# A change to a kernel

A Trainium2 kernel in raw Bass. Each change is traced through the code before it is run; then its result is given, and at the end why.

## The inputs

The reference program's inputs, by name, type and shape:

~~~text
x: float32 [3125, 128]
src: int32 [50000]
dst: int32 [50000]
edge_weight1: float32 [50000, 1]
L1_gnn_W: float32 [128, 128]
L1_gnn_att_src: float32 [4, 32]
L1_gnn_att_dst: float32 [4, 32]
L1_gnn_bias: float32 [128]
L1_gnn_gamma: float32 [128]
L1_gnn_beta: float32 [128]
L2_gnn_W_in: float32 [128, 128]
L2_gnn_b_in: float32 [128]
L2_gnn_Wq: float32 [2, 128, 128]
L2_gnn_bq: float32 [2, 128]
L2_gnn_Wk: float32 [2, 128, 128]
L2_gnn_bk: float32 [2, 128]
L2_gnn_Wv: float32 [2, 128, 128]
L2_gnn_bv: float32 [2, 128]
L2_gnn_We: float32 [2, 1, 128]
L2_gnn_Wskip: float32 [2, 128, 128]
L2_gnn_bskip: float32 [2, 128]
L2_gnn_Wbeta: float32 [2, 384, 1]
L2_gnn_bn_gamma: float32 [2, 128]
L2_gnn_bn_beta: float32 [2, 128]
L3_gnn_Wn: float32 [128, 128]
L3_gnn_bn: float32 [128]
L3_gnn_WQ: float32 [4, 128, 128]
L3_gnn_bQ: float32 [4, 128]
L3_gnn_WK: float32 [4, 128, 128]
L3_gnn_bK: float32 [4, 128]
L3_gnn_WV: float32 [4, 128, 128]
L3_gnn_bV: float32 [4, 128]
L3_gnn_WO: float32 [4, 128, 128]
L3_gnn_bO: float32 [4, 128]
L3_gnn_ln_g: float32 [4, 128]
L3_gnn_ln_b: float32 [4, 128]
L3_gnn_Wout: float32 [128, 128]
L3_gnn_bout: float32 [128]
~~~

## The kernel

This version passes the check below. Parts that the changes do not touch are left out, as marked.

~~~python
from contextlib import ExitStack
import concourse.bass as bass
from concourse import mybir
ALU = mybir.AluOpType
ACT = mybir.ActivationFunctionType
X = mybir.AxisListType.X
F32 = mybir.dt.float32
I32 = mybir.dt.int32
BF16 = mybir.dt.bfloat16
U8 = mybir.dt.uint8
P = 128
D = 128
HEADS = 4
RANKS = 4
RING = 4
RECORDS = 8
GROUP = 5
L1_LAYERS, L2_LAYERS, L3_LAYERS = 1, 2, 4
STEPS = 16
MASKED = 1e30
UNSET = -1e29
EPS_BALL = 1e-7
EPS_LN = 1e-5
SLOT = 16
NULL_KEY = 4095
RANK_VECTOR_TILES = 12
LN_VECTOR_TILES = 15
class Count:
    def __init__(self, sem, base=0):
        self.sem, self.base, self.n = sem, base, 0
    def did(self, instruction, by=1):
        instruction.then_inc(self.sem, by)
        self.n += by
        return self.n
    def need(self, engine, mark):
        if isinstance(self.base, int) and self.base + mark == 0:
            return
        engine.wait_ge(self.sem, self.base + mark)
def spread(ap, axis, n):
    shape = list(ap.shape)
    return ap.unsqueeze(axis).to_broadcast(shape[:axis] + [n] + shape[axis:])
def program(nc, a, out):
    N = a["x"].shape[0]
    E = a["src"].shape[0]
    T = -(-N // P)
    NP = T * P
    LAST = N - (T - 1) * P
    GROUPS = T // GROUP
    EC = 8 * -(-E // (8 * P))
    EROWS = P * EC
    CHUNK = EC // 14
    IC = -(-(E // RANKS + T + E // (RANKS * P) + 3 * RECORDS) // P)
    ITEMS = P * IC
    C = D // HEADS
    EF = E % EC
    EL = E // EC
    assert T % GROUP == 0 and GROUPS % 2 == 1 and EC % 14 == 0 and EL == P - 1 and NP < 4096 and E > RANKS
    with ExitStack() as ctx:
        def sb(name, shape, dt=F32):
            return ctx.enter_context(nc.sbuf_tensor(name, shape, dt))
        def sem(name):
            return ctx.enter_context(nc.semaphore(name))
        edge_rows = nc.dram_tensor("edge_rows", [EROWS, 2 * RANKS], F32).ap()
        key_row = nc.dram_tensor("key_row", [T, P], F32).ap()
        ranked = nc.dram_tensor("ranked", [NP, 4], I32).ap()
        tile_of_item = nc.dram_tensor("tile_of_item", [P, IC], U8).ap()
        group_of_step = nc.dram_tensor("group_of_step", [P, IC], U8).ap()
        step_items = nc.dram_tensor("step_items", [ITEMS, 8], I32).ap()
        slots = nc.dram_tensor("slots", [ITEMS, P, SLOT], F32).ap()
        row_width = [132, 132] + [256] * (L2_LAYERS + L3_LAYERS)
        tables = [nc.dram_tensor(f"table{n}", [NP, w], F32).ap() for n, w in enumerate(row_width)]
        x_all = sb("x_all", [P, T, D])
        h_all = sb("h_all", [P, T, D])
        stage = sb("stage", [P, T * 512])
        acc = sb("acc", [P, T * HEADS * (C + 2)])
        ta = sb("ta", [P, T, D])
        tb = sb("tb", [P, T, D])
        rows = sb("rows", [P, RING, RANKS, 256])
        prod = sb("prod", [P, RANKS, D])
        pv = sb("pv", [P, RING, RANKS, HEADS * (C + 2)])
        slot = sb("slot", [P, RING, SLOT])
        sources = sb("sources", [P, RING, RANKS])
        ident = sb("ident", [P, P])
        onesf = sb("onesf", [P, P])
        tile_row = sb("tile_row", [1, ITEMS], U8)
        counts = sb("counts", [1, 4], I32)
        node_id = sb("node_id", [P, T], I32)
        node_start = sb("node_start", [P, T])
        node_deg = sb("node_deg", [P, T])
        x_id = sb("x_id", [P, T], I32)
        run_max = sb("run_max", [P, T, HEADS])
        qe = sb("qe", [P, T, HEADS])
        s = sb("s", [P, RANKS + 1, HEADS])
        s_w = sb("s_w", [P, RANKS, HEADS])
        mx = sb("mx", [P, HEADS])
        new_max = sb("new_max", [P, HEADS])
        dif = sb("dif", [P, RING, RANKS + 1, HEADS])
        alpha = sb("alpha", [P, RING, HEADS])
        htile = sb("htile", [P, 2, GROUP * D])
        hT = sb("hT", [P, 2, GROUP * D])
        sm = sb("sm", [P, 12, T])
        eps_ln = sb("eps_ln", [P, 1])
        ln_stats = sb("ln_stats", [P, T, 6])
        ln_mv = sb("ln_mv", [P, T, 2])
        left = sb("left", [P, T])
        n_blk = sb("n_blk", [1, 4, T])
        n_blk_i = sb("n_blk_i", [1, 2, T], I32)
        maxT = sb("maxT", [T, 1])
        per_tile = sb("per_tile", [P, 4, T])
        step_grid = sb("step_grid", [P, T])
        item_i = sb("item_i", [P, IC], I32)
        item_f = sb("item_f", [P, IC])
        tile_f = sb("tile_f", [P, IC])
        tile_u = sb("tile_u", [P, IC], U8)
        group_u = sb("group_u", [P, IC], U8)
        step_b = sb("step_b", [P, IC])
        step_off = ta[:, :, :].rearrange("p t d -> p (t d)")[:, 0:2 * IC * GROUP].rearrange("p (k n) -> p k n", k=2)
        step_off_i = tb[:, :, :].rearrange("p t d -> p (t d)")[:, 0:IC * 8].bitcast(I32).rearrange("p (i k) -> p i k", k=8)
        big = stage[:, 0:IC * T]
        big2 = stage[:, IC * T:2 * IC * T]
        group_row = acc[:, :].bitcast(U8)[0:1, 0:ITEMS]
        ps = ctx.enter_context(nc.psum_tensor("ps", [P, 8, 512], F32))
        w = {}
        vec = {}
        weight_parts = [("L1", [a["L1_gnn_W"]]), ("Win", [a["L2_gnn_W_in"]]), ("Wn", [a["L3_gnn_Wn"]]),
                        ("Wout", [a["L3_gnn_Wout"]])]
        vector_parts = [("att_src", [a["L1_gnn_att_src"].rearrange("h c -> (h c)")]),
                        ("att_dst", [a["L1_gnn_att_dst"].rearrange("h c -> (h c)")]),
                        ("L1_bias", [a["L1_gnn_bias"]]), ("L1_gamma", [a["L1_gnn_gamma"]]),
                        ("L1_beta", [a["L1_gnn_beta"]]), ("bin", [a["L2_gnn_b_in"]]),
                        ("bn", [a["L3_gnn_bn"]]), ("bout", [a["L3_gnn_bout"]])]
        for l in range(L2_LAYERS):
            vector_parts.append((f"We_{l}", [a["L2_gnn_We"][l, 0]]))
        for name, parts in weight_parts:
            w[name] = sb("w_" + name, [P, sum(p.shape[1] for p in parts)])
        for name, parts in vector_parts:
            vec[name] = sb("v_" + name, [P, sum(p.shape[0] for p in parts)])
        w_in = sb("w_in", [P, 4 * D])
        b_in = sb("b_in", [P, 4 * D])
        w_out = sb("w_out", [P, D])
        v_out = sb("v_out", [P, 3 * D])
        v_gate = sb("v_gate", [P, L2_LAYERS, 5 * D])
        def into_layer(weights, biases):
            return [(w_in[:, k * D:(k + 1) * D], p) for k, p in enumerate(weights)] + [
                (b_in[:, k * D:(k + 1) * D], p.partition_broadcast(P)) for k, p in enumerate(biases)]
        def into_L2(l):
            return into_layer([a[f"L2_gnn_W{k}"][l] for k in ("k", "v", "q", "skip")],
                              [a[f"L2_gnn_b{k}"][l] for k in ("k", "v", "q", "skip")])
        def into_L3(l):
            return into_layer([a[f"L3_gnn_W{k}"][l] for k in ("K", "V", "Q")],
                              [a[f"L3_gnn_b{k}"][l] for k in ("K", "V", "Q")])
        def out_of_L2(l):
            return [(v_gate[:, l, 0:3 * D], a["L2_gnn_Wbeta"][l].rearrange("k o -> (k o)").partition_broadcast(P)),
                    (v_gate[:, l, 3 * D:4 * D], a["L2_gnn_bn_gamma"][l].partition_broadcast(P)),
                    (v_gate[:, l, 4 * D:5 * D], a["L2_gnn_bn_beta"][l].partition_broadcast(P))]
        def out_of_L3(l):
            return [(w_out[:, :], a["L3_gnn_WO"][l])] + [
                (v_out[:, k * D:(k + 1) * D], a[f"L3_gnn_{n}"][l].partition_broadcast(P))
                for k, n in enumerate(("bO", "ln_g", "ln_b"))]
# ... lines 160 to 172 left out
        stats_did = sem("stats_did")
        record_stored = [sem(f"record_stored{j}") for j in range(RECORDS)]
        record_gathered = [sem(f"record_gathered{j}") for j in range(RECORDS)]
        scan_slots_in = [sem(f"scan_slots_in{j}") for j in range(2)]
        scan_gathered = [[sem(f"scan_gathered{j}_{r}") for r in range(RANKS)] for j in range(2)]
        h_copied = sem("h_copied")
        scan_did, scan_free, scan_slots_free = sem("scan_did"), sem("scan_free"), sem("scan_slots_free")
        record_did = sem("record_did")
# ... lines 181 to 186 left out
        V, A, G, Q = nc.vector, nc.scalar, nc.gpsimd, nc.sync
        def vec_op(ins):
            vector_did.need(V, vector_did.did(ins))
        def act_op(ins):
            scalar_did.need(A, scalar_did.did(ins))
        def tiles(engine, quad):
            word = engine.value_load(tile_row.bitcast(I32)[0:1, bass.ds(quad, 1)], min_val=0, max_val=0x7FFFFFFF)
            return [engine.snap((word >> (8 * j)) & 31).with_bounds(min_val=0, max_val=T - 1) for j in range(4)]
# ... lines 195 to 204 left out
        def scratch(n, dt=F32):
            size = n if dt in (F32, I32) else -(-n // 2)
            v = stage[:, at[0]:at[0] + size]
            at[0] += size + size % 2
            return v if dt == F32 else v.bitcast(dt)
# ... lines 210 to 239 left out
            def _(pool):
                pool_did.did(G.memset(src_e, 0))
                pool_did.did(G.memset(w_e, 0.0))
                pool_did.did(G.memset(dst_e, NULL_KEY))
                pool_did.did(G.iota(iota_i[:, :], [[1, P]], 0, 0))
                pool_did.did(G.iota(part_i[:, :], [[0, 1]], 0, 1))
                pool_did.did(G.memset(onesf[:, :], 1.0))
            @block.vector
            def _(dve):
                pool_did.need(dve, 6)
                vec_op(V.tensor_copy(iota_f[:, :], iota_i[:, :]))
                vec_op(V.tensor_copy(iota_b[:, :], iota_i[:, :]))
                vec_op(V.tensor_copy(part_f[:, :], part_i[:, :]))
                vec_op(V.tensor_scalar(ident[:, :], iota_f[:, :], part_f[:, 0:1], None, ALU.is_equal))
                vec_op(V.tensor_scalar(below[:, :], iota_f[:, :], part_f[:, 0:1], None, ALU.is_gt))
                vec_op(V.tensor_scalar(part_f[:, 0:1], part_f[:, 0:1], float(LAST), None, ALU.is_lt))
                vec_op(V.tensor_scalar(valid[:, :], onesf[:, :], part_f[:, 0:1], None, ALU.mult))
                vec_op(V.memset(eps_ln[:, :], EPS_LN))
                vec_op(V.memset(zero_b, 0.0))
# ... lines 259 to 277 left out
            def _(pe):
                nc.tensor.matmul(hist, zero_b, zero_b[:, 0:T], start=True, stop=False,
                                 skip_group_check=True).then_inc(hots_used, 2)
                with pe.Fori(0, EC // CHUNK // 2) as q:
                    for b in range(2):
                        pe.wait_ge(hots_ready, 4 * q + 2 * b + 2)
                        for c in range(CHUNK):
                            mm = nc.tensor.matmul(hist, lo_hot[b][:, c, :], hi_hot[b][:, c, :],
                                                  start=False, stop=False, skip_group_check=True)
                        mm.then_inc(hots_used, 1)
                tensor_did.did(nc.tensor.matmul(hist, zero_b, zero_b[:, 0:T], start=False, stop=True,
                                                skip_group_check=True))
            @block.gpsimd
            def _(pool):
                for k in range(RANKS):
                    pool_did.did(G.tensor_copy(ebs.bitcast(I32)[:, :, k], src_e[:, k:k + EC]))
                    pool_did.did(G.tensor_copy(ebs[:, :, RANKS + k], w_e[:, k:k + EC]))
            @block.sync
            def _(sp):
                pool_did.need(sp, pool_did.n)
                stored.did(sp.dma_start(edge_rows.rearrange("(p e) k -> p (e k)", p=P),
                                        ebs.rearrange("p e k -> p (e k)")), 16)
                stored.need(sp, stored.n)
        key = sm[:, 2, :]
        pos = sm[:, 3, :]
        n_rev = sm[:, 4, :]
        pos_i = sb("pos_i", [P, T], I32)
        n_i = sb("n_i", [P, T], I32)
        rec = sb("rec", [P, T, 4], I32)
        keyT = sb("keyT", [T, P])
        with nc.Block() as block:
            @block.gpsimd
            def _(pool):
                pool_did.did(G.iota(n_i[:, :], [[P, T]], 0, 1))
            @block.vector
            def _(dve):
                vec_op(V.tensor_copy(cnt, hist))
                pool_did.need(dve, pool_did.n)
                vec_op(V.tensor_copy(n_rev, n_i[:, :]))
                vec_op(V.tensor_scalar(n_rev, n_rev, -1.0, 4095.0, ALU.mult, ALU.add))
                vec_op(V.tensor_scalar(key, cnt, 4095.0, 4096.0, ALU.min, ALU.mult))
                vec_op(V.tensor_tensor(key, key, n_rev, ALU.add))
            @block.tensor
            def _(pe):
                vector_did.need(pe, vector_did.n)
                nc.tensor.matmul(ps[:, 1, 0:T], below[:, :], cnt, start=True, stop=True)
                nc.tensor.matmul(ps[:, 2, 0:T], onesf[:, :], cnt, start=True, stop=True)
                tensor_did.did(nc.tensor.transpose(ps[0:T, 3, 0:P], key, ident[:, :]))
            @block.scalar
            def _(act):
                tensor_did.need(act, tensor_did.n)
                scalar_did.did(A.copy(keyT[:, :], ps[0:T, 3, 0:P]))
            @block.sync
            def _(sp):
                scalar_did.need(sp, scalar_did.n)
                stored.did(sp.dma_start(key_row, keyT[:, :]), 16)
                stored.need(sp, stored.n)
                loaded.did(sp.dma_start(flat(ta[:, :, :]), key_row.rearrange("t p -> (t p)").partition_broadcast(P)), 16)
                loaded.need(sp, loaded.n)
        keys_ready = vector_did.n + 9
        with nc.Block() as block:
            @block.vector
            def _(dve):
                vec_op(V.tensor_copy(sm[:, 5, :], ps[:, 2, 0:T]))
                vec_op(V.tensor_tensor_scan(sm[:, 6, :], onesf[:, 0:T], sm[:, 5, :], 0.0, ALU.mult, ALU.add))
                vec_op(V.tensor_tensor(start, sm[:, 6, :], sm[:, 5, :], ALU.subtract))
                vec_op(V.tensor_tensor(start, start, ps[:, 1, 0:T], ALU.add))
                vec_op(V.tensor_copy(rec[:, :, 0], n_i[:, :]))
                vec_op(V.tensor_copy(rec[:, :, 1], start))
                vec_op(V.tensor_copy(rec[:, :, 2], cnt))
                vec_op(V.memset(rec[:, :, 3], 0))
                vec_op(V.tensor_scalar(sm[:, 5, :], key, -1.0, None, ALU.mult))
                for t in range(RANK_VECTOR_TILES):
                    vec_op(V.tensor_scalar(flat(tb[:, :, :]), flat(ta[:, :, :]), key[:, t:t + 1], 0.0,
                                           ALU.is_gt, ALU.add, accum_out=pos[:, t:t + 1]))
                    vec_op(V.tensor_copy(pos_i[:, t:t + 1], pos[:, t:t + 1]))
                scalar_did.need(dve, scalar_did.n + T - RANK_VECTOR_TILES)
                rest = slice(RANK_VECTOR_TILES, T)
                vec_op(V.tensor_scalar(pos[:, rest], pos[:, rest], float(NP - 1), 0.5, ALU.add, ALU.mult))
                vec_op(V.tensor_copy(pos_i[:, rest], pos[:, rest]))
            @block.scalar
            def _(act):
                vector_did.need(act, keys_ready)
                for t in range(RANK_VECTOR_TILES, T):
                    act_op(A.activation(flat(h_all[:, :, :]), flat(ta[:, :, :]), ACT.Sign, bias=sm[:, 5, t:t + 1],
                                        accum_out=pos[:, t:t + 1]))
            @block.gpsimd
            def _(pool):
                for t in range(T):
                    vector_did.need(pool, min(keys_ready + 2 * t + 2, vector_did.n))
                    scattered.did(G.indirect_dma_start(
                        out=ranked, out_offset=bass.IndirectOffsetOnAxis(ap=pos_i[:, t:t + 1], axis=0),
                        in_=rec[:, t, :], in_offset=None), 16)
            @block.sync
            def _(sp):
                scattered.need(sp, scattered.n)
                loaded.did(sp.dma_start(rec[:, :, :], ranked.rearrange("(t p) c -> p t c", p=P)), 16)
                loaded.need(sp, loaded.n)
        def vector_block(*steps):
            with nc.Block() as block:
                @block.vector
                def _(dve):
                    for step in steps:
                        vec_op(step())
        def load_and_wait(*copies):
            with nc.Block() as block:
                @block.sync
                def _(sp):
                    for dst, src in copies:
                        loaded.did(sp.dma_start(dst, src), 16)
                    loaded.need(sp, loaded.n)
        vector_block(
            lambda: V.tensor_scalar(x_id[:, :], rec[:, :, 0], float(N - 1), None, ALU.min),
            lambda: V.tensor_copy(node_id[:, :], rec[:, :, 0]),
            lambda: V.tensor_copy(node_start[:, :], rec[:, :, 1]),
            lambda: V.tensor_copy(node_deg[:, :], rec[:, :, 2]),
            lambda: V.tensor_copy(left[:, :], rec[:, :, 2]))
        with nc.Block() as block:
            @block.tensor
            def _(pe):
                tensor_did.did(nc.tensor.transpose(ps[0:T, 0, 0:P], node_deg[:, :], ident[:, :]))
            @block.vector
            def _(dve):
                tensor_did.need(dve, tensor_did.n)
                vec_op(V.tensor_reduce(maxT[:, :], ps[0:T, 0, 0:P], X, ALU.max))
        with nc.Block() as block:
            @block.tensor
            def _(pe):
                tensor_did.did(nc.tensor.transpose(ps[0:1, 1, 0:T], maxT[:, :], ident[0:T, 0:T]))
            @block.vector
            def _(dve):
                tensor_did.need(dve, tensor_did.n)
                row = lambda k: n_blk[:, k, :]
                vec_op(V.tensor_scalar(row(0), ps[0:1, 1, 0:T], float(RANKS - 1), None, ALU.add))
                vec_op(V.tensor_copy(n_blk_i[:, 0, :], row(0)))
                vec_op(V.tensor_scalar(n_blk_i[:, 1, :], n_blk_i[:, 0, :], 2, None, ALU.arith_shift_right))
                vec_op(V.tensor_copy(row(0), n_blk_i[:, 1, :]))
                vec_op(V.tensor_tensor_scan(row(2), onesf[0:1, 0:T], row(0), 0.0, ALU.mult, ALU.add))
                vec_op(V.tensor_tensor(row(1), row(2), row(0), ALU.subtract))
                vec_op(V.memset(row(3), 0.0))
                vec_op(V.tensor_reduce(n_blk[:, 3, 0:GROUPS], row(0).rearrange("p (g k) -> p g k", k=GROUP), X, ALU.max))
                vec_op(V.tensor_tensor_scan(n_blk[:, 3, GROUPS:2 * GROUPS], onesf[0:1, 0:GROUPS],
                                            n_blk[:, 3, 0:GROUPS], 0.0, ALU.mult, ALU.add))
                vec_op(V.tensor_copy(n_blk_i[:, 0, 0:1], n_blk[:, 2, T - 1:T]))
                vec_op(V.tensor_scalar(n_blk_i[:, 0, 1:2], n_blk[:, 2, T - 1:T], float(RING - 1), None, ALU.add))
                vec_op(V.tensor_scalar(n_blk_i[:, 0, 2:3], n_blk[:, 3, 2 * GROUPS - 1:2 * GROUPS], 1.0, None, ALU.add))
                vec_op(V.tensor_scalar(counts[:, 0:1], n_blk_i[:, 0, 1:2], 2, None, ALU.arith_shift_right))
                vec_op(V.tensor_scalar(counts[:, 1:2], n_blk_i[:, 0, 0:1], 3, None, ALU.arith_shift_right))
                vec_op(V.tensor_scalar(counts[:, 0:1], counts[:, 0:1], 2.0, None, ALU.max))
                vec_op(V.tensor_scalar(counts[:, 1:2], counts[:, 1:2], 1.0, None, ALU.add))
                vec_op(V.tensor_scalar(counts[:, 2:3], n_blk_i[:, 0, 2:3], 1, None, ALU.arith_shift_right))
                vec_op(V.tensor_scalar(counts[:, 2:3], counts[:, 2:3], 2.0, None, ALU.max))
                vec_op(V.tensor_scalar(counts[:, 3:4], counts[:, 2:3], -1.0, None, ALU.add))
            @block.gpsimd
            def _(pool):
                pool_did.did(G.iota(item_i[:, :], [[1, IC]], 0, IC))
        with nc.Block() as block:
            @block.tensor
            def _(pe):
                tensor_did.did(nc.tensor.matmul(ps[:, 2, 0:4 * T], onesf[0:1, :], n_blk[:, :, :].rearrange("p k t -> p (k t)"),
                                                start=True, stop=True))
            @block.vector
            def _(dve):
                tensor_did.need(dve, tensor_did.n)
                vec_op(V.tensor_copy(per_tile[:, :, :].rearrange("p k t -> p (k t)"), ps[:, 2, 0:4 * T]))
                vec_op(V.tensor_copy(item_f[:, :], item_i[:, :]))
                blocks, before, upto = per_tile[:, 0, :], per_tile[:, 1, :], per_tile[:, 2, :]
                g_blocks, g_upto = per_tile[:, 3, 0:GROUPS], per_tile[:, 3, GROUPS:2 * GROUPS]
                all_items = per_tile[:, 2, T - 1:T]
                by_tile = big.rearrange("p (i t) -> p i t", t=T)
                by_group = big2[:, 0:IC * GROUPS].rearrange("p (i g) -> p i g", g=GROUPS)
                by_both = big.rearrange("p (i k g) -> p i k g", k=GROUP, g=GROUPS)
                vec_op(V.tensor_tensor(by_tile, spread(item_f[:, :], 2, T), spread(upto, 1, IC), ALU.is_ge))
                vec_op(V.tensor_reduce(tile_f[:, :], by_tile, X, ALU.add))
                vec_op(V.tensor_scalar(tile_f[:, :], tile_f[:, :], float(T - 1), None, ALU.min))
                vec_op(V.tensor_copy(tile_u[:, :], tile_f[:, :]))
                vec_op(V.tensor_tensor(by_group, spread(item_f[:, :], 2, GROUPS), spread(g_upto, 1, IC), ALU.is_ge))
                vec_op(V.tensor_reduce(tile_f[:, :], by_group, X, ALU.add))
                vec_op(V.tensor_scalar(tile_f[:, :], tile_f[:, :], float(GROUPS - 1), None, ALU.min))
                vec_op(V.tensor_copy(group_u[:, :], tile_f[:, :]))
                vec_op(V.tensor_tensor(by_group, by_group, spread(g_blocks, 1, IC), ALU.mult))
                vec_op(V.tensor_reduce(step_b[:, :], by_group[:, :, 0:GROUPS - 1], X, ALU.add))
                vec_op(V.tensor_tensor(step_b[:, :], item_f[:, :], step_b[:, :], ALU.subtract))
                vec_op(V.tensor_tensor(by_group, spread(tile_f[:, :], 2, GROUPS), spread(iota_f[:, 0:GROUPS], 1, IC), ALU.is_equal))
                for k, what in ((0, blocks), (1, before)):
                    grid = what.rearrange("p (g k) -> p k g", k=GROUP)
                    vec_op(V.tensor_copy(step_grid[:, :], grid))
                    vec_op(V.tensor_tensor(by_both, spread(by_group, 2, GROUP),
                                           spread(step_grid[:, :].rearrange("p (k g) -> p k g", g=GROUPS), 1, IC), ALU.mult))
                    vec_op(V.tensor_reduce(step_off[:, k, :], by_both, X, ALU.add))
                off = lambda k: step_off[:, k, :].rearrange("p (i k) -> p i k", k=GROUP)
                vec_op(V.tensor_tensor(off(0), off(0), spread(step_b[:, :], 2, GROUP), ALU.is_gt))
                vec_op(V.tensor_tensor(off(1), off(1), spread(step_b[:, :], 2, GROUP), ALU.add))
                vec_op(V.tensor_scalar(off(1), off(1), all_items, None, ALU.subtract))
                vec_op(V.tensor_tensor(off(1), off(1), off(0), ALU.mult))
                vec_op(V.tensor_scalar(off(1), off(1), all_items, None, ALU.add))
                vec_op(V.memset(step_off_i[:, :, :], 0))
                vec_op(V.tensor_copy(step_off_i[:, :, 0:GROUP], off(1)))
            @block.gpsimd
            def _(pool):
                for t in range(T):
                    x_gathered.did(G.indirect_dma_start(
                        out=x_all[:, t, :], out_offset=None, in_=a["x"],
                        in_offset=bass.IndirectOffsetOnAxis(ap=x_id[:, t:t + 1], axis=0)), 16)
                x_gathered.need(pool, x_gathered.n)
            @block.sync
            def _(sp):
                vector_did.need(sp, vector_did.n)
                stored.did(sp.dma_start(tile_of_item, tile_u[:, :]), 16)
                stored.did(sp.dma_start(group_of_step, group_u[:, :]), 16)
                stored.did(sp.dma_start(step_items.rearrange("(p i) k -> p (i k)", p=P),
                                        step_off_i[:, :, :].rearrange("p i k -> p (i k)")), 16)
                stored.need(sp, stored.n)
                loaded.did(sp.dma_start(tile_row[:, :], tile_of_item.rearrange("(o p) i -> o (p i)", o=1)), 16)
                loaded.did(sp.dma_start(group_row, group_of_step.rearrange("(o p) i -> o (p i)", o=1)), 16)
                loaded.need(sp, loaded.n)
        def layer_norm(dst, src, relu=False, gamma=None, beta=None, stats_at=None, factors_only=False):
            stats, mean_var, rstd, shift = ln_stats[:, :, :], ln_mv[:, :, :], sm[:, 0, :], sm[:, 1, :]
            with nc.Block() as block:
                @block.vector
                def _(dve):
                    if stats_at is None:
                        for t in range(T):
                            mark = vector_did.did(V.bn_stats(stats[:, t, :], src[:, t, :]))
                        vector_did.need(dve, mark)
                    else:
                        dve.wait_ge(stats_did, stats_at)
                    for t in range(T):
                        mark = vector_did.did(V.bn_aggr(mean_var[:, t, :], stats[:, t, :]))
                    scalar_did.need(dve, scalar_did.n + 1)
                    vec_op(V.reciprocal(rstd, rstd))
                    vec_op(V.scalar_tensor_tensor(out=shift, in0=mean_var[:, :, 0], scalar=-1.0, in1=rstd,
                                                  op0=ALU.mult, op1=ALU.mult))
                    if factors_only:
                        return
                    for t in range(LN_VECTOR_TILES):
                        did = vector_did.did(V.tensor_scalar(dst[:, t, :], src[:, t, :], rstd[:, t:t + 1], shift[:, t:t + 1],
                                                             ALU.mult, ALU.add))
                    part = dst[:, 0:LN_VECTOR_TILES, :]
                    vector_did.need(dve, did)
                    if relu:
                        vec_op(V.tensor_scalar(part, part, 0.0, None, ALU.max))
                    if gamma is not None:
                        vec_op(V.tensor_tensor(part, part, spread(gamma, 1, LN_VECTOR_TILES), ALU.mult))
                        vec_op(V.tensor_tensor(part, part, spread(beta, 1, LN_VECTOR_TILES), ALU.add))
                        part = dst[:, LN_VECTOR_TILES:T, :]
                        scalar_did.need(dve, scalar_did.n + 1 + T - LN_VECTOR_TILES)
                        vec_op(V.tensor_tensor(part, part, spread(gamma, 1, T - LN_VECTOR_TILES), ALU.mult))
                        vec_op(V.tensor_tensor(part, part, spread(beta, 1, T - LN_VECTOR_TILES), ALU.add))
                after_shift = vector_did.n
                if not factors_only:
                    after_shift -= (4 if gamma is not None else 1 if relu else 0) + LN_VECTOR_TILES
                @block.scalar
                def _(act):
                    vector_did.need(act, after_shift - 2)
                    scalar_did.did(A.activation(rstd, mean_var[:, :, 1], ACT.Sqrt, bias=eps_ln[:, 0:1]))
                    if factors_only:
                        return
                    vector_did.need(act, after_shift)
                    for t in range(LN_VECTOR_TILES, T):
                        scalar_did.did(A.activation(dst[:, t, :], src[:, t, :], ACT.Relu if relu else ACT.Identity,
                                                    bias=shift[:, t:t + 1], scale=rstd[:, t:t + 1]))
        layer_norm(None, x_all[:, :, :], factors_only=True)
        TW = row_width[0]
        table_rows = stage[:, 0:T * TW].rearrange("p (t d) -> p t d", d=TW)
        y2_all = sb("y2_all", [P, T])
        index_of = sb("index_of", [P, RECORDS], I32)
        record = sb("record", [P, RECORDS, SLOT])
        with nc.Block() as block:
            @block.vector
            def _(dve):
                for first, credit in ((record_did, 1), (scan_did, 1), (step_did, RING * STEPS + 1), (ring_free, RING),
                                      (scan_free, 2 * RANKS), (scan_slots_free, 2)):
                    V.sem_inc(first, credit)
            @block.tensor
            def _(pe):
                nc.tensor.sem_inc(evacuated, GROUP)
                nc.tensor.sem_inc(projected, GROUP + 1)
            @block.scalar
            def _(act):
                A.sem_inc(turned, 1)
            @block.sync
            def _(sp):
                for j in range(RECORDS):
                    sp.sem_inc(record_stored[j], 16)
        with nc.Block() as block:
            @block.scalar
            def _(act):
                for t in range(T):
                    scalar_did.did(A.activation(h_all[:, t, :], x_all[:, t, :], ACT.Relu, bias=sm[:, 1, t:t + 1],
                                                scale=sm[:, 0, t:t + 1]))
                for t in range(T):
                    if t == 0:
                        scalar_did.need(act, scalar_did.n)
                    scalar_did.did(A.activation(ta[:, t, :], h_all[:, t, :], ACT.Square, accum_out=y2_all[:, t:t + 1]))
                scalar_did.need(act, scalar_did.n)
                act_op(A.copy(table_rows[:, :, D], y2_all[:, :]))
                act_op(A.copy(table_rows[:, :, 0:D], h_all[:, :, :]))
            @block.vector
            def _(dve):
                vec_op(V.memset(table_rows[:, :, D + 1:TW], 0.0))
                n = dve.value_load(counts[0:1, 1:2], min_val=1, max_val=ITEMS // RECORDS - 2)
                with dve.Fori(0, n) as q:
                    tile_of = tiles(dve, q * 2) + tiles(dve, q * 2 + 1)
                    for j in range(RECORDS):
                        did = Count(record_did, q * (5 * RECORDS) + (5 * j + 1))
                        t = tile_of[j]
                        dve.wait_ge(record_stored[j], q * 16 + 16)
                        dve.wait_ge(record_did, q * (5 * RECORDS) + (5 * j + 1))
                        node = node_start[:, bass.ds(t, 1)]
                        rest = left[:, bass.ds(t, 1)]
                        did.did(V.tensor_scalar(index_of[:, j:j + 1], node, float(E), None, ALU.min))
                        did.did(V.tensor_scalar(record[:, j, 3 * RANKS:4 * RANKS], rank_f, rest, None, ALU.is_lt))
                        did.need(dve, 2)
                        did.did(V.tensor_scalar(node, node, float(RANKS), None, ALU.add))
                        did.did(V.tensor_scalar(rest, rest, -float(RANKS), None, ALU.add))
                        did.did(V.tensor_scalar(record[:, j, 2 * RANKS:3 * RANKS], record[:, j, 3 * RANKS:4 * RANKS],
                                                MASKED, -MASKED, ALU.mult, ALU.add))
            @block.gpsimd
            def _(pool):
                n = pool.value_load(counts[0:1, 1:2], min_val=1, max_val=ITEMS // RECORDS - 2)
                with pool.Fori(0, n) as q:
                    for j in range(RECORDS):
                        pool.wait_ge(record_did, q * (5 * RECORDS) + (5 * j + 2))
                        pool.sem_inc(pool_go, 1)
                        G.indirect_dma_start(
                            out=record[:, j, 0:2 * RANKS], out_offset=None, in_=edge_rows,
                            in_offset=bass.IndirectOffsetOnAxis(ap=index_of[:, j:j + 1], axis=0)
                        ).then_inc(record_gathered[j], 16)
            @block.sync
            def _(sp):
                n = sp.value_load(counts[0:1, 1:2], min_val=1, max_val=ITEMS // RECORDS - 2)
                with sp.Fori(0, n) as q:
                    for j in range(RECORDS):
                        sp.wait_ge(record_did, q * (5 * RECORDS) + (5 * j + 6))
                        sp.wait_ge(record_gathered[j], q * 16 + 16)
                        sp.dma_start(slots[bass.ds(q * RECORDS + j, 1), :, :].rearrange("o p k -> p (o k)"),
                                     record[:, j, :]).then_inc(record_stored[j], 16)
                for j in range(RECORDS):
                    sp.wait_ge(record_stored[j], n * 16 + 16)
                    sp.sem_inc(sync_go, 1)
        projections, groups_added = [0], [0]
        ln_flat = ln_stats[:, :, :].rearrange("p t k -> p (t k)")
        def project(src, weight, bias, dst_of, cols, table=None, width=0, afterwards=(), plus=None,
                    dst=None, stats=False):
            added = groups_added[0]
            groups_added[0] += GROUPS if plus is not None else 0
            base = projections[0] * T
            projections[0] += 1
            with nc.Block() as block:
                @block.scalar
                def _(act):
                    def stage_group(group, j):
                        A.copy(htile[:, j, :], src[:, bass.ds(group * (GROUP * D), GROUP * D)]).then_inc(staged_tile, 1)
                    def turn(group, j):
                        act.wait_ge(transposed, group + (base // GROUP + 1))
                        act.wait_ge(projected, group * GROUP + (base + 1))
                        A.copy(hT[:, j, 0:4 * D], ps[:, 5, :])
                        A.copy(hT[:, j, 4 * D:GROUP * D], ps[:, 6, 0:D]).then_inc(turned, 1)
                    stage_group(0, 0)
                    with act.Fori(0, GROUPS // 2) as q:
                        stage_group(q * 2 + 1, 1)
                        turn(q * 2, 0)
                        stage_group(q * 2 + 2, 0)
                        turn(q * 2 + 1, 1)
                    turn(GROUPS - 1, 0)
                @block.tensor
                def _(pe):
                    def transposes(group, j):
                        pe.wait_ge(staged_tile, group + (base // GROUP + 1))
                        pe.wait_ge(turned, group + (base // GROUP + 1))
                        for k in range(GROUP):
                            mm = nc.tensor.transpose(ps[:, 5 + k // 4, (k % 4) * D:(k % 4) * D + D],
                                                     htile[:, j, k * D:(k + 1) * D], ident[:, :])
                        mm.then_inc(transposed, 1)
                    def products(group, j):
                        pe.wait_ge(turned, group + (base // GROUP + 2))
                        for k in range(GROUP):
                            pe.wait_ge(evacuated, group * GROUP + (base + k + 1))
                            nc.tensor.matmul(ps[:, k, 0:cols], hT[:, j, k * D:(k + 1) * D], weight, start=True,
                                             stop=True).then_inc(projected, 1)
                    transposes(0, 0)
                    with pe.Fori(0, GROUPS // 2) as q:
                        transposes(q * 2 + 1, 1)
                        products(q * 2, 0)
                        transposes(q * 2 + 2, 0)
                        products(q * 2 + 1, 1)
                    products(GROUPS - 1, 0)
                @block.vector
                def _(dve):
                    with dve.Fori(0, T // GROUP) as q:
                        for k in range(GROUP):
                            dve.wait_ge(projected, q * GROUP + (base + GROUP + k + 2))
                            if bias is None:
                                V.tensor_scalar(dst_of(q * GROUP + k), ps[:, k, 0:cols], 1.0, None, ALU.mult
                                                ).then_inc(evacuated, 1)
                            else:
                                V.tensor_tensor(dst_of(q * GROUP + k), ps[:, k, 0:cols], bias, ALU.add
                                                ).then_inc(evacuated, 1)
                        if plus is not None:
                            group = bass.ds(q * (GROUP * D), GROUP * D)
                            dve.wait_ge(evacuated, q * GROUP + (base + 2 * GROUP))
                            V.tensor_tensor(plus[:, group], plus[:, group], dst[:, group], ALU.add).then_inc(group_added, 1)
                            if stats:
                                dve.wait_ge(group_added, q + (added + 1))
                                for k in range(GROUP):
                                    V.bn_stats(ln_flat[:, bass.ds(q * (GROUP * 6) + k * 6, 6)],
                                               plus[:, bass.ds(q * (GROUP * D) + k * D, D)]).then_inc(stats_did, 1)
                    for n, step in enumerate(afterwards):
                        if n == 0:
                            dve.wait_ge(evacuated, base + GROUP + T)
                        vec_op(step())
                if table is out:
                    @block.gpsimd
                    def _(pool):
                        for t in range(T):
                            rows_here = P if t < T - 1 else LAST
                            pool.wait_ge(group_added, added + t // GROUP + 1)
                            out_stored.did(G.indirect_dma_start(
                                out=out, out_offset=bass.IndirectOffsetOnAxis(ap=node_id[0:rows_here, t:t + 1], axis=0),
                                in_=x_all[0:rows_here, t, :], in_offset=None), 16)
                        out_stored.need(pool, out_stored.n)
                elif table is not None:
                    @block.gpsimd
                    def _(pool):
                        for t in range(T):
                            pool.wait_ge(evacuated, base + GROUP + t + 1)
                            scattered.did(G.indirect_dma_start(
                                out=table, out_offset=bass.IndirectOffsetOnAxis(ap=node_id[:, t:t + 1], axis=0),
                                in_=stage[:, t * width:t * width + table.shape[1]], in_offset=None), 16)
                        scattered.need(pool, scattered.n)
        def scatter(table, width, meanwhile=()):
            with nc.Block() as block:
                @block.vector
                def _(dve):
                    for step in meanwhile:
                        vec_op(step())
                @block.gpsimd
                def _(pool):
                    for t in range(T):
                        scattered.did(G.indirect_dma_start(
                            out=table, out_offset=bass.IndirectOffsetOnAxis(ap=node_id[:, t:t + 1], axis=0),
                            in_=stage[:, t * width:t * width + table.shape[1]], in_offset=None), 16)
                    scattered.need(pool, scattered.n)
# ... lines 722 to 726 left out
        RG = RANKS * GROUP
# ... lines 728 to 741 left out
        MESSAGE_PARTS = 14
        MESSAGES = 24
        STEP = MESSAGES + RANKS * 26
        scatter(tables[0], TW, (lambda: V.memset(u_all, 0.0), lambda: V.memset(state[:, :], 0.0)))
        with nc.Block() as block:
            @block.sync
            def _(sp):
                n = sp.value_load(counts[0:1, 2:3], min_val=2, max_val=ITEMS // 2 - 1)
                with sp.Fori(0, n) as q:
                    for j in range(2):
                        sp.wait_ge(scan_slots_free, q * 2 + (j + 1))
                        sp.sem_inc(sync_go, 1)
                        for k in range(GROUP):
                            item = sp.value_load(step_items[bass.ds(q * 2 + j, 1), k:k + 1], min_val=0, max_val=ITEMS - 1)
                            sp.dma_start(slot0[:, j, k, :], slots[bass.ds(item, 1), :, :].rearrange("o p k -> p (o k)")
                                         ).then_inc(scan_slots_in[j], 16)
            @block.gpsimd
            def _(pool):
                n = pool.value_load(counts[0:1, 2:3], min_val=2, max_val=ITEMS // 2 - 1)
                with pool.Fori(0, n) as q:
                    for j in range(2):
# ... lines 763 to 772 left out
            def _(act):
                n = act.value_load(counts[0:1, 2:3], min_val=2, max_val=ITEMS // 2 - 1)
                with act.Fori(0, n) as q:
                    for j in range(2):
                        g = act.value_load(group_row[0:1, bass.ds(q * 2 + j, 1)], min_val=0, max_val=GROUPS - 1)
                        act.wait_ge(scan_slots_free, q * 2 + (j + 1))
                        act.sem_inc(scalar_go, 1)
                        A.copy(h_copy[:, j, :], flat(h_all[:, :, :])[:, bass.ds(g * (GROUP * D), GROUP * D)]
                               ).then_inc(h_copied, 1)
            @block.vector
            def _(dve):
                n = dve.value_load(counts[0:1, 3:4], min_val=1, max_val=ITEMS // 2 - 2)
                def group_of(step):
                    return dve.value_load(group_row[0:1, bass.ds(step, 1)], min_val=0, max_val=GROUPS - 1)
                class Messages:
                    def __init__(self, j, pair, g):
                        self.j, self.pair, self.part = j, pair, 0
                        self.y2 = spread(y2_all[:, bass.ds(g * GROUP, GROUP)], 1, RANKS)
# ... lines 791 to 857 left out
                    def between():
                        if ahead is not None and ahead.part < MESSAGE_PARTS:
                            ahead.next(did)
# ... lines 861 to 949 left out
            def _(dve):
                vec_op(V.tensor_tensor(ta[:, :, :], total_v, h_all[:, :, :], ALU.mult))
                vec_op(V.tensor_reduce(k5, ta[:, :, :], X, ALU.add))
                vec_op(V.tensor_scalar(k4, node_deg[:, :], 1.0, None, ALU.max))
                vec_op(V.reciprocal(k4, k4))
            @block.scalar
            def _(act):
                for t in range(T):
                    scalar_did.did(A.activation(tb[:, t, :], total_v[:, t, :], ACT.Square, accum_out=k6[:, t:t + 1]))
                scalar_did.need(act, scalar_did.n)
                scalar_did.did(A.activation(nrm, k6, ACT.Sqrt))
# ... lines 961 to 964 left out
        def horner(c):
            return lambda: V.tensor_tensor(series, series, sq, ALU.mult), \
                lambda: V.tensor_scalar(series, series, c, None, ALU.add)
# ... lines 968 to 980 left out
            def _(act):
                scalar_did.did(A.activation(k1, k1, ACT.Ln))
# ... lines 983 to 990 left out
            def _(act):
                scalar_did.did(A.activation(k1, k1, ACT.Tanh))
# ... lines 993 to 1015 left out
        def attention(table, width, heads, kind, loads, att_dst=None):
# ... lines 1017 to 1021 left out
            W = heads * (Ch + extra)
# ... lines 1023 to 1025 left out
            with nc.Block() as block:
                @block.sync
                def _(sp):
                    for dst, src in loads:
                        params_in.did(sp.dma_start(dst, src), 16)
                    n = sp.value_load(counts[0:1, 0:1], min_val=2, max_val=ITEMS // RING - 2)
                    before = sp.snap(n * phase)
                    steps_before = sp.snap(n * (phase * RING * STEPS) + (phase * STEPS + 1))
# ... lines 1034 to 1042 left out
                def _(pool):
                    n = pool.value_load(counts[0:1, 0:1], min_val=2, max_val=ITEMS // RING - 2)
                    before = pool.snap(n * phase)
                    with pool.Fori(0, n) as q:
# ... lines 1047 to 1056 left out
                def _(act):
                    n = act.value_load(counts[0:1, 0:1], min_val=2, max_val=ITEMS // RING - 2)
                    before = act.snap(n * phase)
                    with act.Fori(0, n) as q:
                        for j in range(RING):
                            act.wait_ge(shifted, before * RING + q * RING + (j + 1))
                            weights = pv[:, j, :, 0:W].rearrange("p r (h c) -> p r h c", h=heads)[:, :, :, Ch]
                            A.activation(weights, dif[:, j, 0:RANKS, 0:heads], ACT.Exp)
                            A.activation(alpha[:, j, 0:heads], dif[:, j, RANKS, 0:heads], ACT.Exp).then_inc(exp_did, 1)
                @block.tensor
                def _(pe):
                    n = pe.value_load(counts[0:1, 0:1], min_val=2, max_val=ITEMS // RING - 2)
                    before = pe.snap(n * phase)
                    with pe.Fori(0, n) as q:
                        for j in range(RING):
                            pe.wait_ge(ring_free, before * RING + q * RING + (RING + j + 1))
                            for r in range(RANKS):
                                mm = nc.tensor.matmul(ps[:, j % 2, 0:W], ident[:, :], pv[:, j, r, 0:W],
                                                      start=(r == 0), stop=(r == RANKS - 1))
                            mm.then_inc(summed, 1)
                @block.vector
                def _(dve):
                    n = dve.value_load(counts[0:1, 0:1], min_val=2, max_val=ITEMS // RING - 2)
                    before = dve.snap(n * phase)
                    steps_before = dve.snap(n * (phase * RING * STEPS) + ((phase + RING) * STEPS + 1))
                    def scale_sums(did, t, j):
                        sums = acc[:, bass.ds(t * (HEADS * (C + 2)), W)].rearrange("p (h c) -> p h c", h=heads)
                        return did.did(V.tensor_tensor(sums, sums, spread(alpha[:, j, 0:heads], 2, Ch + extra), ALU.mult))
                    def add_item(did, t, j, scaled, last=False):
                        sums = acc[:, bass.ds(t * (HEADS * (C + 2)), W)]
                        did.need(dve, scaled)
                        did.did(V.tensor_tensor(sums, sums, ps[:, j % 2, 0:W], ALU.add), by=STEPS - did.n if last else 1)
                    def step(quad, k, t, t_old=None):
# ... lines 1090 to 1092 left out
                        def op(ins):
                            did.need(dve, did.did(ins))
                        SM, S, NM = s[:, :, 0:heads], s[:, 0:RANKS, 0:heads], new_max[:, 0:heads]
# ... lines 1096 to 1141 left out
                        else:
                            V.memset(mx[:, 0:1], 0.0).then_inc(step_did, STEPS - did.n)
                    here = tiles(dve, 0)
                    step(0, 0, here[0])
                    for k in range(1, RING):
                        step(0, k, here[k], here[k - 1])
                    with dve.Fori(1, n) as q:
                        t_before = tiles(dve, q - 1)[RING - 1]
                        here = tiles(dve, q)
                        step(q, 0, here[0], t_before)
                        for k in range(1, RING):
                            step(q, k, here[k], here[k - 1])
                    did = Count(step_did, dve.snap(steps_before + n * (RING * STEPS)))
                    t = tiles(dve, n - 1)[RING - 1]
                    dve.wait_ge(step_did, did.base)
                    dve.wait_ge(summed, dve.snap((before + n) * RING))
# ... lines 1158 to 1161 left out
        def sums_of(heads, extra):
            Ch = D // heads
            view = acc[:, :].rearrange("p (t w) -> p t w", t=T)[:, :, 0:heads * (Ch + extra)]
            return view.rearrange("p t (h c) -> p t h c", h=heads)
        def add_to_x(what):
            vector_block(lambda: V.tensor_tensor(x_all[:, :, :], x_all[:, :, :], what, ALU.add))
        clear_sums = (lambda: V.memset(acc[:, :], 0.0),
                      lambda: V.memset(run_max[:, :, :], UNSET))
        def node_sum(src):
            with nc.Block() as block:
                @block.tensor
                def _(pe):
                    nc.tensor.matmul(ps[:, 0, 0:D], valid[:, :], src[:, T - 1, :], start=True, stop=False)
                    with pe.Fori(0, GROUPS - 1) as q:
                        for k in range(GROUP):
                            nc.tensor.matmul(ps[:, 0, 0:D], onesf[:, :], flat(src)[:, bass.ds(q * (GROUP * D) + k * D, D)],
                                             start=False, stop=False)
                    for t in range(T - GROUP, T - 1):
                        mm = nc.tensor.matmul(ps[:, 0, 0:D], onesf[:, :], src[:, t, :], start=False, stop=(t == T - 2))
                    tensor_did.did(mm)
# ... lines 1182 to 1245 left out
                def _(act):
                    scalar_did.did(A.activation(gate, gate, ACT.Exp, scale=-1.0))
# ... lines 1248 to 1261 left out
                def _(act):
                    scalar_did.did(A.activation(col[:, 3, :], ps[:, 0, 0:D], ACT.Sqrt, bias=eps_ln[:, 0:1], scale=1.0 / N))
# ... lines 1264 to 1291 left out
_INS = ["x", "src", "dst", "edge_weight1"] + [f"L1_gnn_{n}" for n in ("W", "att_src", "att_dst", "bias", "gamma", "beta")] + [
# ... lines 1293 to 1295 left out
def kernel(**inputs):
# ... lines 1297 to 1302 left out
    for name in _INS:
        arr = _np.ascontiguousarray(inputs[name])
        arrays[f"in_{name}"] = arr
        args[name] = nc.dram_tensor(f"in_{name}", arr.shape, _mybir.dt.from_np(arr.dtype), kind="ExternalInput").ap()
    shape = tuple(inputs["x"].shape)
    out = nc.dram_tensor("out_x", shape, _mybir.dt.float32, kind="ExternalOutput").ap()
# ... lines 1309 to 1312 left out
~~~

## The check

Each version is built for the chip and then run in the instruction-level simulator with its race detector on. The run must end, and the outputs must be finite and agree with the reference within bounds. A version can fail by a data race, a semaphore race, a deadlock, NaN or inf, wrong values, a read of memory that it has not written, or a refusal by the build. The simulator fills memory that was never written with NaN and refuses most reads of bytes that still belong to an earlier tile.

## Change 1, to the kernel above

~~~diff
--- before.py
+++ after.py
@@ -588,7 +588,6 @@
                         rest = left[:, bass.ds(t, 1)]
                         did.did(V.tensor_scalar(index_of[:, j:j + 1], node, float(E), None, ALU.min))
                         did.did(V.tensor_scalar(record[:, j, 3 * RANKS:4 * RANKS], rank_f, rest, None, ALU.is_lt))
-                        did.need(dve, 2)
                         did.did(V.tensor_scalar(node, node, float(RANKS), None, ALU.add))
                         did.did(V.tensor_scalar(rest, rest, -float(RANKS), None, ALU.add))
                         did.did(V.tensor_scalar(record[:, j, 2 * RANKS:3 * RANKS], record[:, j, 3 * RANKS:4 * RANKS],
~~~

### Trace

1. The diff has one hunk, in the Vector stream of the record loop. It deletes `did.need(dve, 2)`, which expands to `wait_ge(record_did, q*40 + 5j+1 + 2)`. It sits between the two ops that fill `index_of[:, j]` and `record[:, j, 12:16]` and the three ops that step `node`, step `rest` and fill `record[:, j, 8:12]`. No increment, shape, buffer or index changes.

2. Counts first. The credit block gives `record_did` 1. Per record five instructions each call `did.did`, so five increments remain. For q=0, j=0 the base is 1 and the values run 2, 3, 4, 5, 6. For j=1 the head wait is 0+5+1 = 6, met after record 0. At j=7 the base is 36 and the end is 41; q=1, j=0 waits for 40+1 = 41. The last trip follows the same arithmetic. No wait loses its increment.

3. Other engines on this semaphore: Pool waits `q*40 + 5j+2`, which is the first increment of record j. Sync waits `5j+6`, all five, and then `record_gathered[j]`. Neither used the removed wait. Does the Pool wait now accept a different increment? Op 1 is still the first issued after the head wait, on one strict FIFO queue, just as op 2 stood directly behind op 1 before the edit. The meaning of 5j+2 does not move. No hang appears, and no semaphore fault shows here.

4. Now the accesses of one record, q=0, j=0, tile t:
   op 1 reads `node_start[:, t]`, writes `index_of[:, 0]`;
   op 2 reads `left[:, t]` as `rest`, writes `record[:, 0, 12:16]`;
   op 3 reads and writes `node_start[:, t]`;
   op 4 reads and writes `left[:, t]`;
   op 5 reads `record[:, 0, 12:16]`, writes `record[:, 0, 8:12]`.

5. Question: does anything order op 3's write of `node` after op 1's read, and op 4's write of `rest` after op 2's read? Both are write-after-read pairs on one engine. The queue starts op 1 before op 3 and op 2 before op 4, and each operand is a single column read at the start. The Trainium skill does not say outright that write-after-read on this engine needs a semaphore, so this pair is left as the weaker one.

6. Question: does anything order op 5's read of `record[:, 0, 12:16]` after op 2's write? The waits between them in the new text: none. `dve.wait_ge(record_stored[j], ...)` and `dve.wait_ge(record_did, ...)` both precede op 1; the base wait of 1 is met before op 2 issues. The next wait, for 6, comes after op 5. So the pair is a same-engine read-after-write with only issue order behind it.

7. Is issue order enough? The Trainium skill's VectorE page states that the pipeline DRAIN does not make a same-engine read-after-write safe, and that the vendor's compiler wants a semaphore there. The same page reports that one intervening DVE op removed the staleness in measurement, and here ops 3 and 4 intervene. So stale values on silicon are not established, but that measurement is no semaphore ordering, and a race detector asks for an ordering edge. The deleted line was the only one.

8. The same pair at other trips: for q=0, j=3 the base is 16, op 2 raises 18 and nothing waits for 18 before op 5 reads `record[:, 3, 12:16]`. The last trip repeats it. Every record on every schedule has the uncovered pair, from the very first one.

9. Across records: could record j+1 touch the same `node` column (neighbouring items often share a tile) before record j's step lands? The head wait `record_did >= 5(j+1)+1` covers all five increments of record j, so that closes.

10. Values: with issue order honoured in execution, op 5 would compute mask*1e30 - 1e30 from the new mask, so finite and right numbers are plausible. No space, operand or initialisation changes follow from removing a wait, and the trip counts are untouched.

11. Forecast: the first fault met is the unordered read of `record[:, j, 3 * RANKS:4 * RANKS]` by op 5 against op 2's write, present on the first record and certain in the dependency graph. The write-after-read pairs on `node` and `rest` rank below it. Wrong values are a remote alternative; a pass would need the checker to count two intervening Vector ops as order. A data race is expected.

Verdict before the run: it fails with a data race (chance of passing: 8 in 100).

### Result

The version failed with a data race.

~~~text
RaceCondition: Single-core race (core 0)
READ(record) without proper synchronization with prior op WRITE(record) which is DVE instruction #188, but this READ is only synchronized with DVE instructions through #186.
Prior Instruction I-1067 : DVE TensorScalarPtr out=[dt.float32@record_set+12:[[128, 128], [1, 4]]] in=[dt.float32@iota_f_set:[[128, 128], [1, 4]], dt.float32@left_set:R[DVE_tmp_1068][[25, 128], [1, 1]]] op0=AluOpType.is_lt reverse0=False op1=AluOpType.bypass reverse1=False apply_transpose=False is_tensor_scalar_addr=False is_scalar_tensor_tensor=False is_tensor_tensor_scan=False negate_second_output=False  update:S[record_did]++1
Current Instruction I-1072 : DVE TensorScalarPtr out=[dt.float32@record_set+8:[[128, 128], [1, 4]]] in=[dt.float32@record_set+12:[[128, 128], [1, 4]], 1000000000000000000000000000000, -1000000000000000000000000000000] op0=AluOpType.mult reverse0=False op1=AluOpType.add reverse1=False apply_transpose=False is_tensor_scalar_addr=False is_scalar_tensor_tensor=False is_tensor_tensor_scan=False negate_second_output=False  update:S[record_did]++1
~~~

## Trying a fix

Step 6 found this fault: I-1072 is op 5, reading `record` from column 12, and I-1067, DVE #188, is op 2. The head wait covers only through #186. The repair must order op 2 before op 5; a wait directly before op 5 still leaves ops 3 and 4 free.

~~~diff
--- before.py
+++ after.py
@@ -591,4 +591,5 @@
                         did.did(V.tensor_scalar(node, node, float(RANKS), None, ALU.add))
                         did.did(V.tensor_scalar(rest, rest, -float(RANKS), None, ALU.add))
+                        did.need(dve, 2)
                         did.did(V.tensor_scalar(record[:, j, 2 * RANKS:3 * RANKS], record[:, j, 3 * RANKS:4 * RANKS],
                                                 MASKED, -MASKED, ALU.mult, ALU.add))
~~~

The wait for base + 2 orders op 2's write before op 5's read in every record. Ops 3 and 4 have raised the semaphore's promised count already, but their increments follow those of ops 1 and 2 on one queue, as with the Pool wait for the first increment. The remaining risk is the write-after-read pairs on `node` and `rest`; the check passed ops 3 and 4 before reporting I-1072, so it is small. No count changes. Chance of passing: 92 in 100.

The patched version passed the check.

The run confirms that a wait for base + 2 before op 5 is enough for the check; the patched version was not run on a chip. The sentence before the patch that gives #186 to the head wait goes further than the message, which names no wait; for the first record that wait is for 1, which the credit of the earlier block already meets. The patch cures the fault and adds no more order than the read needs. It gives up part of the deletion: op 5 waits again, while the steps of `node` and `rest` issue without the removed wait. That the write-after-read pairs pass the check is confirmed too.

## Why change 1 failed

The rule that decides the case comes from the message: a read of what an earlier op of the same engine wrote needs synchronization that reaches the writer, such as a wait on its increment, and issue order gives the checker no such edge. Before the change, `did.need(dve, 2)` directly after op 2 covered the read.

The chip is unclear: the Trainium skill's VectorE page denies that the DRAIN makes such a read safe, yet reports that one intervening op removed the staleness.

The trace in hindsight. The forecast was right, and step 6 decided it. One slip in step 6: "The next wait, for 6, comes after op 5". The next wait on Vector is `dve.wait_ge(record_stored[j], q * 16 + 16)`, for 16 at q=0, j=1; the wait for 6 follows it. Both come after op 5, so the conclusion stands. The other counts (6, 36, 41, 18) recompute. Step 5 left the write-after-read pairs on `node` and `rest` open. The patched version still has no wait between them, so the checker accepts them; the chip is not settled. Step 10's finite values are a guess that no run shows.

To carry over. When a same-engine wait is removed or moved in raw Bass, list, for the read-after-write pairs, every later op that reads what an earlier one wrote, and check that synchronization that reaches the writer, such as a wait on the increment of the writer or of a later compute op of that engine, or an explicit drain, still precedes each such reader; ops in between are not an ordering edge for the checker.
